# A change to a kernel

A Trainium2 kernel in Tile for eight cores. Each change is traced through the code before it is run; then its result is given, and at the end why.

## The inputs

From the reference program:

~~~python
kernel_name = 'mk_adaln_d2_jaxref_r8_d86b5f'
~~~

The reference program's inputs, by name, type and shape, before any split over the cores:

~~~text
L0_attn_x: bfloat16 [8, 512, 128]
L0_attn_w_qkv: bfloat16 [384, 128]
L0_attn_w_out: bfloat16 [128, 128]
L0_ffn_gate_kernel: bfloat16 [128, 8]
L0_ffn_w0_kernel: bfloat16 [8, 128, 256]
L0_ffn_w1_kernel: bfloat16 [8, 128, 256]
L0_ffn_wo_kernel: bfloat16 [8, 256, 128]
L0_c: bfloat16 [8, 128]
L0_wmod: bfloat16 [128, 768]
L1_attn_ln_g: bfloat16 [128]
L1_attn_ln_b: bfloat16 [128]
L1_attn_W_hidden: bfloat16 [128, 512]
L1_attn_b_hidden: bfloat16 [512]
L1_attn_W_qk: bfloat16 [128, 256]
L1_attn_b_qk: bfloat16 [256]
L1_attn_os_gamma: bfloat16 [2, 256]
L1_attn_os_beta: bfloat16 [2, 256]
L1_attn_W_out: bfloat16 [256, 128]
L1_attn_b_out: bfloat16 [128]
L1_ffn_w1: bfloat16 [8, 128, 512]
L1_ffn_b1: bfloat16 [8, 512]
L1_ffn_w2: bfloat16 [8, 512, 128]
L1_ffn_b2: bfloat16 [8, 128]
L1_c: bfloat16 [8, 128]
L1_wmod: bfloat16 [128, 768]
~~~

## The kernel

This version passes the check below. Parts that the changes do not touch are left out, as marked.

~~~python
import contextlib
import ml_dtypes
import numpy as np
import concourse.bass as bass
from concourse import mybir
F32 = mybir.dt.float32
BF = mybir.dt.bfloat16
I32 = mybir.dt.int32
ALU = mybir.AluOpType
ACTF = mybir.ActivationFunctionType
AX = mybir.AxisListType
ET = mybir.EngineType
PSUM = bass.MemoryType.PSUM
CORES = ("core_a", "core_b", "hbm")
NCORES = 8
S = 512
D = 128
NH = 16
NE = 8
EPS = 1e-5
SHIFT = 73.0
DEN_FLOOR = 1e-37
RD_LIMIT = 1e32
NT = S // 128
CT = 2
W = CT * 128
NCH = NT // CT
def input_shard_spec():
    return {
        "L0_attn_x": (CORES, None, None),
        "L0_c": (CORES, None),
        "L1_c": (CORES, None),
        "L1_ffn_w1": (CORES, None, None),
        "L1_ffn_b1": (CORES, None),
        "L1_ffn_w2": (CORES, None, None),
        "L1_ffn_b2": (CORES, None),
    }
# ... lines 38 to 47 left out
    block = (col[:, None] // 8 == swap[None, :] // 8).astype(np.float32)
# ... lines 49 to 61 left out
def kernel(tc, ins, outs):
# ... lines 63 to 68 left out
    V, A, P, G = nc.vector, nc.scalar, nc.tensor, nc.gpsimd
    with (
        tc.tile_pool(name="cst", bufs=1) as cst,
        tc.tile_pool(name="wk", bufs=3) as wk,
        tc.tile_pool(name="pp", bufs=6) as pp,
        tc.tile_pool(name="sp6", bufs=4) as sp6,
        tc.tile_pool(name="wk2", bufs=2) as wk2,
        tc.tile_pool(name="wk1", bufs=1) as wk1,
        contextlib.ExitStack() as stack,
    ):
        ps0_stack = contextlib.ExitStack()
        ps0 = ps0_stack.enter_context(tc.tile_pool(name="ps0", bufs=1, space=PSUM))
        early = [ps0.tile([128, 512], F32, name="early%d" % i) for i in range(8)]
        def sb(shape, dt, name):
            return cst.tile(shape, dt, name=name)
        def bank(shape, name, dt=F32):
            return psP.tile(shape, dt, name=name, tag="P")
# ... lines 86 to 117 left out
        wh = sb([128, 512], BF, "wh")
# ... lines 119 to 121 left out
        brow = sb([1, 512 + 256 + 512], BF, "brow")
# ... lines 123 to 134 left out
        fw1 = sb([128, 512], BF, "fw1")
# ... lines 136 to 139 left out
        one = sb([1, W], BF, "one")
# ... lines 141 to 154 left out
        def ln_stats(src, nt):
            st = wk.tile([128, nt, 6], F32, name="st", tag="st")
            mv = wk.tile([128, nt, 2], F32, name="mv", tag="mv")
            for i in range(nt):
                V.bn_stats(st[:, i, :], src[:, i, :])
            for i in range(nt):
                V.bn_aggr(mv[:, i, :], st[:, i, :])
            ve = wk.tile([128, nt], F32, name="ve", tag="ve")
            V.tensor_scalar_add(ve[:], mv[:, :, 1], EPS)
            rs = wk.tile([128, nt], F32, name="rs", tag="rs")
            G.tensor_tensor(rs[:], ve[:], neg_half[:, 0:nt], ALU.pow)
            return mv, rs
        def normalize(dst, src, mv, rs, nt):
            for i in range(nt):
                V.tensor_scalar(dst[:, i, :], src[:, i, :], mv[:, i, 0:1], rs[:, i : i + 1], ALU.subtract, ALU.mult)
        def transposes(tp, src, nt):
            for i in range(nt):
                P.transpose(tp[:, i, :], src[:, i, :], ident)
            return tp.rearrange("p t c -> p (t c)")
        def transpose_to(src, nt, name):
            return transposes(bank([128, nt, 128], name, BF)[:], src, nt)
        def mod_cols(ps, l, slots):
            for k, s in enumerate(slots):
                for hl in range(2):
                    P.matmul(
                        ps[:, k : k + 1], wm[:, l, s * D : (s + 1) * D], sc_hl[:, hl, l : l + 1], start=hl == 0, stop=hl == 1
                    )
# ... lines 182 to 191 left out
        def rope(ps, dst, ch):
            rp = wk1.tile([128, 2, W], BF, name="rp", tag="rp")
            V.tensor_mul(rp[:], ps, cs[:, ch])
            V.tensor_add(dst[ch][0:64, 0, :], rp[0:64, 0, :], rp[0:64, 1, :])
            V.tensor_add(dst[ch][64:128, 1, :], rp[64:128, 0, :], rp[64:128, 1, :])
        def project(t, ch, ps):
            for r in range(2):
                P.matmul(ps[:, r, :], wqk_t[:, t, r * 128 : (r + 1) * 128], h1t[ch][:])
            return ps
        def mask_q(ch, j):
            for g in range(4):
                h = 4 * g + j
                V.tensor_scalar_mul(qm[ch][j][:, g, :], qh[ch][:, g // 2, :], heads[:, h : h + 1])
        with tc.manual_schedule(engines={ET.Pool, ET.DVE, ET.PE, ET.Activation}):
            wz_ps, wt_ps, tp0, tp1, k0_ps, q0_ps, k1_ps, kn_ps = early
            c_ps = kn_ps
            def dummies(n):
                for _ in range(n):
                    P.matmul(wz_ps[:, 0:256], wz[:, 0:128], wz[:])
# ... lines 211 to 254 left out
            def two(t):
                return t[:].rearrange("p (r w) -> p r w", r=2)
# ... lines 257 to 267 left out
            rp = wk1.tile([128, 2, W], BF, name="rp", tag="rp")
# ... lines 269 to 273 left out
            A.activation(qh[0][64:128, 0, :], q0_ps[0:64, 0:W], ACTF.Square)
            A.activation(qh[0][0:64, 1, :], q0_ps[64:128, 0:W], ACTF.Square)
            P.matmul(wt_ps[:, 0:128], wq_n[:, 2, :], ident)
            A.copy(wv_t[:], wt_ps[:, 0:128])
            for ch in range(NCH):
                A.activation(kh[ch][64:128, 0, :], kscale[64:128, :], ACTF.Copy, scale=kmax[64:128, :])
                A.activation(kh[ch][0:64, 1, :], kscale[0:64, :], ACTF.Copy, scale=kmax[0:64, :])
            mask_q(0, 0)
            rope(two(k1_ps), kh, 1)
            v_ps = kn_ps[:].rearrange("p (t d) -> p t d", t=NT)
            for t in range(NT):
                P.matmul(v_ps[:, t, :], h1t[t // CT][:, (t % CT) * 128 : (t % CT + 1) * 128], wv_t[:])
            dummies(3)
# ... lines 287 to 293 left out
        ps_stack = contextlib.ExitStack()
        psS = ps_stack.enter_context(tc.tile_pool(name="psS", bufs=3, space=PSUM, reuse_waits="tile"))
        psP = ps_stack.enter_context(tc.tile_pool(name="psP", bufs=2, space=PSUM, reuse_waits="tile"))
        mb = sb([128, 8], F32, "mb")
        wot = sb([128, D], BF, "wot")
        wo_g = [sb([128, 4, D], BF, "wo_g%d" % e) for e in range(0, NE, 2)]
        fw2_g = sb([128, 4, D], BF, "fw2_g")
        wout_g = sb([128, 2, D], BF, "wout_g")
# ... lines 302 to 304 left out
        scb = sb([128, 2, 2, 128], BF, "scb")
        x_mid = [sb([128, CT, D], F32, "x_mid_%d" % ch) for ch in range(NCH)]
        x_2 = [sb([128, CT, D], F32, "x_2_%d" % ch) for ch in range(NCH)]
        x_2p = [sb([128, CT, D], F32, "x_2p_%d" % ch) for ch in range(NCH)]
        x_3 = [sb([128, CT, D], F32, "x_3_%d" % ch) for ch in range(NCH)]
# ... lines 310 to 312 left out
        ot = [sb([128, W], BF, "ot%d" % ch) for ch in range(NCH)]
        h2t = [sb([128, W], BF, "h2t%d" % ch) for ch in range(NCH)]
        hw = [[sb([128, 2, W], BF, "hw%d_%d" % (ch, e)) for e in range(0, NE, 2)] for ch in range(NCH)]
        rd_max = sb([128, NCH], F32, "rd_max")
        rd_t = [sb([128, W], F32, "rd%d" % ch) for ch in range(NCH)]
        wgt = [sb([128, CT, 8], BF, "wgt%d" % ch) for ch in range(NCH)]
        gt = [[sb([128, 2, W], BF, "gt%d_%d" % (ch, e)) for e in range(NE)] for ch in range(NCH)]
        bad = sb([128, NCH], BF, "bad")
        flag = sb([1, 1], I32, "flag")
        def gate_floor(dst, src, tmp, half):
            V.tensor_scalar_max(tmp[0], src, 0.25)
            V.scalar_tensor_tensor(tmp[0], src, -1.0, tmp[0], ALU.mult, ALU.max)
            V.tensor_scalar(tmp[1], src, 0.0, 1.0 if half else 2.0, ALU.is_ge, ALU.mult)
            V.scalar_tensor_tensor(dst, tmp[1], -0.5 if half else -1.0, tmp[0], ALU.add, ALU.mult)
        def prep_cols():
            ps = bank([128, 8], "mb_ps")
            mod_cols(ps, 0, (2, 3, 4))
            mod_cols(ps[:, 3:5], 1, (3, 4))
            for l in range(2):
                P.matmul(ps[:, 5 + l : 6 + l], lnrow[:, l, :], one[:, 0:1])
            V.tensor_copy(mb[:, 0:7], ps[:, 0:7])
            V.tensor_scalar_add(mb[:, 2:3], mb[:, 2:3], 1.0)
            V.tensor_scalar_add(mb[:, 4:5], mb[:, 4:5], 1.0)
            tmp = wk.tile([128, 2], F32, name="gtmp", tag="gtmp")
            gate_floor(mb[:, 0:1], mb[:, 0:1], (tmp[:, 0:1], tmp[:, 1:2]), False)
            wo_s = sb([128, D], BF, "wo_s")
            V.tensor_scalar_mul(wo_s[:], wo_n[:], mb[:, 0:1])
            yield
            ps = bank([128, D], "wot_ps")
            P.matmul(ps[:], wo_s[:], ident)
            V.tensor_copy(wot[:], ps[:])
        def prep_rows():
            V.tensor_copy(scb[:], sc_hl[:].unsqueeze(3).to_broadcast([128, 2, 2, 128]))
            wmr = wm[:].rearrange("p l (s d) -> p l s d", s=6)
            ps = bank([128, 4, D], "mr_ps")
            for hl in range(2):
                P.matmul(ps[:, 0:3, :], scb[:, hl, 1, :], wmr[:, 1, 0:3, :], start=hl == 0, stop=hl == 1)
            yield
            for hl in range(2):
                P.matmul(ps[:, 3, :], scb[:, hl, 1, :], wmr[:, 1, 5, :], start=hl == 0, stop=hl == 1)
            V.tensor_copy(rowp[:, 0, :], ps[:, 0, :])
            V.tensor_scalar_add(rowp[:, 1, :], ps[:, 1, :], 1.0)
            gsrc = sb([128, 3, D], F32, "gsrc")
            gtmp = sb([128, 2, 3, D], F32, "grow_tmp")
            V.tensor_copy(gsrc[:, 0:2, :], ps[:, 2:4, :])
            gate_floor(grow[:, 0:2, :], gsrc[:, 0:2, :], (gtmp[:, 0, 0:2], gtmp[:, 1, 0:2]), False)
            yield
            ps = bank([128, D], "mr_ps2")
            for hl in range(2):
                P.matmul(ps[:], scb[:, hl, 0, :], wmr[:, 0, 5, :], start=hl == 0, stop=hl == 1)
            V.tensor_copy(gsrc[:, 2, :], ps[:])
            gate_floor(grow[:, 2, :], gsrc[:, 2, :], (gtmp[:, 0, 2], gtmp[:, 1, 2]), True)
            for e in range(0, NE * 2, 4):
                G.tensor_mul(wo_g[e // 4][:], wo[:, e : e + 4, :], grow[:, 2:3, :].to_broadcast([128, 4, D]))
            G.tensor_mul(wout_g[:], wout[:], grow[:, 0:1, :].to_broadcast([128, 2, D]))
            G.tensor_mul(gbias[:], bo_r[:], grow[:, 0:2, :])
            G.tensor_mul(fw2_g[:], fw2[:], grow[:, 1:2, :].to_broadcast([128, 4, D]))
        def prep_q(ch):
            ps = project(0, ch, bank([128, 2, W], "q_ps1"))
            rope(ps[:], qh, ch)
            G.tensor_mul(qh[ch][64:128, 0, :], qh[ch][0:64, 0, :], qh[ch][0:64, 0, :])
            G.tensor_mul(qh[ch][0:64, 1, :], qh[ch][64:128, 1, :], qh[ch][64:128, 1, :])
            for j in range(4):
                yield
                mask_q(ch, j)
        def heat(ps, n):
            for _ in range(n):
                P.matmul(ps, wz[:, 0:128], wz[:, 0 : ps.shape[-1]])
        pv = [None] * NCH
        def scores(ch, j, kc):
            sp = psS.tile([128, 4, W], F32, name="sp", tag="S")
            for g in range(4):
                for c in range(4):
                    P.matmul(
                        sp[32 * c : 32 * c + 32, g, :],
                        kh[kc // CT][:, g // 2, (kc % CT) * 128 + 32 * c : (kc % CT) * 128 + 32 * c + 32],
                        qm[ch][j][:, g, :],
                        tile_position=(0, 32 * c),
                    )
            return sp
        def exp(sp):
            pt = pp.tile([128, 4, W], BF, name="pt", tag="pt")
            A.activation(pt[:], sp[:], ACTF.Exp)
            return pt
        def values(ch, j, kc, pt):
            first, last = j == 0 and kc == 0, j == 3 and kc == NT - 1
            if first:
                pv[ch] = bank([128, 2, W], "pv%d" % ch)
                for g in range(4):
                    P.matmul(
                        pv[ch][32 * g : 32 * g + 32, 1, :], one[:, 0:32], tiny[:],
                        start=True, stop=False, tile_position=(0, 32 * g), skip_group_check=True,
                    )
            for n in range(2):
                for g in range(4):
                    wts = vm[j][:, kc, 32 * g : 32 * g + 32] if n == 0 else ones_j[:, j, :]
                    P.matmul(
                        pv[ch][32 * g : 32 * g + 32, n, :], wts, pt[:, g, :],
                        start=False, stop=last, tile_position=(0, 32 * g), skip_group_check=True,
                    )
        def finish_attention(ch):
            rd = rd_t[ch]
            for i in range(CT):
                o = slice(i * 128, (i + 1) * 128)
                V.reciprocal(rd[:, o], pv[ch][:, 1, o])
                V.tensor_mul(ot[ch][:, o], pv[ch][:, 0, o], rd[:, o])
        def check_sums(ch):
            V.reduce_max(rd_max[:, ch : ch + 1], rd_t[ch][:], axis=AX.X)
            V.tensor_scalar(bad[:, ch : ch + 1], rd_max[:, ch : ch + 1], RD_LIMIT, None, ALU.is_gt)
        def l0_front(ch, warm_up=0):
            ts = slice(ch * CT, (ch + 1) * CT)
            op = bank([128, CT, D], "op")
            heat(op[:].rearrange("p t d -> p (t d)"), warm_up)
            for i in range(CT):
                P.matmul(op[:, i, :], ot[ch][:, i * 128 : (i + 1) * 128], wot[:])
            V.tensor_add(x_mid[ch][:], op[:], x_b[:, ts, :])
            mv, rs = ln_stats(x_mid[ch][:], CT)
            yield
            xn = wk.tile([128, CT, D], BF, name="xn2", tag="xn")
            normalize(xn, x_mid[ch][:], mv, rs, CT)
            yield
            tp = bank([128, CT * 64], "tp2")
            heat(tp[:], 2 * warm_up)
            tp = transposes(tp[:].bitcast(BF).rearrange("p (t c) -> p t c", t=CT), xn, CT)
            yield
            V.tensor_scalar(h2t[ch][:], tp, mb[:, 2:3], mb[:, 1:2], ALU.mult, ALU.add)
            yield
            lp = bank([128, 256], "lp")
            heat(lp[:], warm_up // 2)
            lp = lp[:, 0 : CT * NE].rearrange("p (t n) -> p t n", t=CT)
            for i in range(CT):
                P.matmul(lp[:, i, :], h2t[ch][:, i * 128 : (i + 1) * 128], gate_w[:])
            yield
            lg = lg16[:, ts, :]
            V.tensor_copy(lg[:, :, 0:8], lp)
            top = wk.tile([128, CT, 8], F32, name="top", tag="top")
            rep = wk.tile([128, CT, 16], F32, name="rep", tag="rep")
            for i in range(CT):
                V.max(top[:, i, :], lg[:, i, 0:8])
            mid = wk.tile([128, CT], F32, name="mid", tag="mid")
            V.tensor_add(mid[:], top[:, :, 0], top[:, :, 1])
            ex = wk.tile([128, CT, 8], F32, name="ex", tag="ex")
            V.scalar_tensor_tensor(
                ex[:], mid[:].unsqueeze(2).to_broadcast([128, CT, 8]), -0.5, lg[:, :, 0:8], ALU.mult, ALU.add
            )
            V.tensor_copy(mr_vals[:, ts, 0:2], top[:, :, 0:2])
            for i in range(CT):
                V.match_replace(rep[:, i, :], mr_vals[:, ch * CT + i, :], lg[:, i, :], 3.0e38)
            msk = wk.tile([128, CT, 8], F32, name="msk", tag="msk")
            V.tensor_scalar(msk[:], rep[:, :, 0:8], 2.0e38, None, ALU.is_ge)
            yield
            A.activation(ex[:], ex[:], ACTF.Tanh)
            yield
            V.scalar_tensor_tensor(wgt[ch][:], ex[:], 1.0, msk[:], ALU.add, ALU.mult)
        def weigh(ch, small=False, warm_up=0):
            n = 2 if small else 4
            for e0 in range(0, NE, n):
                bc = bank([128, 2, W], "bc") if small else psS.tile([128, 4, W], F32, name="bc", tag="S")
                heat(bc[:, 0, :], warm_up if e0 == 0 else 0)
                for e in range(n):
                    for i in range(CT):
                        P.matmul(
                            bc[:, e, i * 128 : (i + 1) * 128],
                            wgt[ch][:, i, e0 + e : e0 + e + 1].to_broadcast([128, 128]),
                            ident,
                        )
                for e in range(0, n, 2):
                    V.tensor_mul(
                        hw[ch][(e0 + e) // 2][:], bc[:, e : e + 2, :],
                        h2t[ch][:].unsqueeze(1).to_broadcast([128, 2, W]),
                    )
                yield
        ab_t, s_t, yp_t = {}, {}, {}
        def hid(ch, e, warm_up=0):
            ab = psS.tile([128, 2, 512], F32, name="ab", tag="S")
            heat(ab[:, 0, 0:256], warm_up)
            for c in range(2):
                P.matmul(ab[:, 0, c * W : (c + 1) * W], w0[:, e, c * 128 : (c + 1) * 128], h2t[ch][:])
            for c in range(2):
                P.matmul(ab[:, 1, c * W : (c + 1) * W], w1[:, e, c * 128 : (c + 1) * 128], hw[ch][e // 2][:, e % 2, :])
            ab_t[ch, e] = ab
        def act(ch, e, copy=False):
            ab = ab_t.pop((ch, e))
            s = sp6.tile([128, 2 * W], BF, name="s", tag="s")
            A.activation(s[:], ab[:, 0, :], ACTF.Silu)
            b = ab[:, 1, :]
            if copy:
                bs = sp6.tile([128, 2 * W], BF, name="bs", tag="bs")
                A.copy(bs[:], b)
                b = bs[:]
            s_t[ch, e] = s[:], b, copy
        def mul(ch, e):
            s, b, copy = s_t.pop((ch, e))
            (G if copy else V).tensor_mul(gt[ch][e][:].rearrange("p c w -> p (c w)"), s, b)
        def down(ch, e):
            if e == 0:
                yp_t[ch] = bank([128, CT, D], "yp")
            for c in range(2):
                for i in range(CT):
                    P.matmul(
                        yp_t[ch][:, i, :], gt[ch][e][:, c, i * 128 : (i + 1) * 128], wo_g[e // 2][:, 2 * (e % 2) + c, :],
                        start=e == 0 and c == 0 and i == 0, stop=e == NE - 1 and c == 1, skip_group_check=True,
                    )
            if e == NE - 1:
                V.tensor_add(x_2[ch][:], yp_t[ch][:], x_mid[ch][:])
        def experts_loop(ch):
            for e0 in (0, 4):
                hx = wk1.tile([128, 4, W], BF, name="ex_hw", tag="ex_hw")
                gx = wk1.tile([128, 4, 2 * W], BF, name="ex_gx", tag="ex_gx")
                for e in (0, 2):
                    V.tensor_copy(hx[:, e : e + 2, :], hw[ch][(e0 + e) // 2][:])
                with tc.For_i(0, 4) as e:
                    ab = psS.tile([128, 2, 512], F32, name="ex_ab", tag="S")
                    for k, (w, h) in enumerate(((w0, h2t[ch][:]), (w1, hx[:, bass.ds(e, 1), :].squeeze(1)))):
                        for c in range(2):
                            P.matmul(
                                ab[:, k, c * W : (c + 1) * W],
                                w[:, bass.ds(e + e0, 1), c * 128 : (c + 1) * 128].squeeze(1), h,
                            )
                    s = wk1.tile([128, 512], BF, name="ex_s1", tag="ex_s1")
                    A.activation(s[:], ab[:, 0, :], ACTF.Silu)
                    V.tensor_mul(gx[:, bass.ds(e, 1), :].squeeze(1), s[:], ab[:, 1, :])
                for e in range(4):
                    V.tensor_copy(gt[ch][e0 + e][:].rearrange("p c w -> p (c w)"), gx[:, e, :])
        def exact_attention():
            on = cst.tile([128, NT, D], BF, name="ex_on")
            qx = cst.tile([128, NT, 2, 128], BF, name="ex_qx")
            kx = cst.tile([128, 2, S], BF, name="ex_kx")
            for ch in range(NCH):
                for i in range(CT):
                    V.tensor_copy(qx[:, ch * CT + i, :, :], qh[ch][:, :, i * 128 : (i + 1) * 128])
                V.tensor_copy(kx[:, :, ch * W : (ch + 1) * W], kh[ch][:])
            V.tensor_add(vd[:], vm[0][:], vm[1][:])
            for j in (2, 3):
                V.tensor_add(vd[:], vd[:], vm[j][:])
            with tc.For_i(0, 2) as hf, tc.For_i(0, 8) as h8, tc.For_i(0, NT) as t:
                cols = bass.ds(hf * 64 + h8 * 8, 8)
                q1 = wk1.tile([128, 128], BF, name="ex_q", tag="ex_q")
                V.tensor_scalar_mul(
                    q1[:], qx[:, bass.ds(t, 1), bass.ds(hf, 1), :].squeeze(1).squeeze(1), heads[:, bass.ds(hf * 8 + h8, 1)]
                )
                sp = psS.tile([128, 1024], F32, name="ex_s", tag="S")
                P.matmul(sp[:, 0:S], q1[:], kx[:, bass.ds(hf, 1), :].squeeze(1))
                mx = wk.tile([128, 1], F32, name="ex_mx", tag="ex_mx")
                V.reduce_max(mx[:], sp[:, 0:S], axis=AX.X)
                V.tensor_scalar_mul(mx[:], mx[:], -1.0)
                pe = wk1.tile([128, NT, 128], BF, name="ex_p", tag="ex_p")
                den = wk.tile([128, 1], F32, name="ex_den", tag="ex_den")
                A.activation(
                    pe[:].rearrange("p t c -> p (t c)"), sp[:, 0:S], ACTF.Exp, bias=mx[:], accum_out=den[:]
                )
                tp = transpose_to(pe, NT, "ex_t")
                pT = wk1.tile([128, S], BF, name="ex_pT", tag="ex_pT")
                V.tensor_copy(pT[:], tp)
                os = bank([128, 8], "ex_o")
                for kc in range(NT):
                    P.matmul(os[:], pT[:, kc * 128 : (kc + 1) * 128], vd[:, kc, cols], start=kc == 0, stop=kc == NT - 1)
                V.reciprocal(den[:], den[:])
                V.tensor_scalar_mul(on[:, bass.ds(t, 1), cols].squeeze(1), os[:], den[:])
            for ch in range(NCH):
                V.tensor_copy(ot[ch][:], transpose_to(on[:, ch * CT : (ch + 1) * CT, :], CT, "ex_ot"))
        def l1_front(ch, warm_up=4):
            mv, rs = ln_stats(x_2[ch][:], CT)
            hh = wk.tile([128, CT, D], F32, name="hh", tag="hh")
            for i in range(CT):
                V.scalar_tensor_tensor(
                    hh[:, i, :], x_2[ch][:, i, :], mv[:, i, 0:1], rowp[:, 1, :], ALU.subtract, ALU.mult
                )
            yield
            for i in range(CT):
                V.scalar_tensor_tensor(hh[:, i, :], hh[:, i, :], rs[:, i : i + 1], rowp[:, 0, :], ALU.mult, ALU.add)
            mv, rs = ln_stats(hh, CT)
            yield
            xn = wk.tile([128, CT, D], BF, name="xn4", tag="xn")
            normalize(xn, hh, mv, rs, CT)
            qp = psS.tile([128, 2, CT, 256], F32, name="qp", tag="S")[:, 0]
            hp = psS.tile([128, 4, W], F32, name="hp", tag="S")
            heat(qp[:, 0, :], warm_up)
            for i in range(CT):
                P.matmul(
                    qp[:, i, :], one[:, 0:128], brow[:, 512:768], start=i == 0, stop=False, skip_group_check=True
                )
            for c in range(4):
                P.matmul(
                    hp[:, c, :], brow[:, c * 128 : (c + 1) * 128], one[:, 0:W],
                    start=c % 2 == 0, stop=False, skip_group_check=True,
                )
            tp = transpose_to(xn, CT, "tp4")
            yield
            n4t = wk2.tile([128, W], BF, name="n4t", tag="n4t")
            V.tensor_scalar(n4t[:], tp, mb[:, 5:6], mb[:, 6:7], ALU.mult, ALU.add)
            for i in range(CT):
                P.matmul(
                    qp[:, i, :], n4t[:, i * 128 : (i + 1) * 128], wqk[:], start=False, stop=True, skip_group_check=True
                )
            for c in range(4):
                P.matmul(
                    hp[:, c, :], wh[:, c * 128 : (c + 1) * 128], n4t[:], start=False, stop=True, skip_group_check=True
                )
            qs = wk2.tile([128, CT, 256], BF, name="qs", tag="qs")
            A.activation(qs[:], qp, ACTF.Silu)
            hs = wk2.tile([128, 4, W], BF, name="hs", tag="hs")
            A.activation(hs[:], hp[:], ACTF.Silu)
            yield
            for i in range(CT):
                V.tensor_mul(q_all[ch][i][:], qs[:, i : i + 1, :].to_broadcast([128, 2, 256]), osg[:])
            for i in range(CT):
                V.tensor_add(q_all[ch][i][:], q_all[ch][i][:], osb[:])
            yield
            V.tensor_mul(u_all[ch][:], hs[:, 0:2, :], hs[:, 2:4, :])
            hr = wk2.tile([128, CT, D], F32, name="hr", tag="hr")
            G.tensor_mul(hr[:], hh[:], grow[:, 0:1, :].to_broadcast([128, CT, D]))
            G.tensor_add(hr[:], hr[:], gbias[:, 0:1, :].to_broadcast([128, CT, D]))
            G.tensor_add(x_2p[ch][:], hr[:], x_2[ch][:])
        def run(gen):
            for _ in gen:
                pass
        def advance(gen):
            next(gen, None)
        with tc.manual_schedule(engines={ET.PE, ET.Activation}):
            steps = [(ch, j, kc) for ch in range(NCH) for j in range(4) for kc in range(NT)]
            per = 4 * NT
            prep = {}
            pc, pr, pq, fr, wg = prep_cols(), prep_rows(), prep_q(1), l0_front(0), weigh(0, small=True)
            for i, gens in {
                3: [pq], 6: [pq], 7: [pc], 9: [pr], 10: [pr, pq], 11: [pc], 13: [pr], per: [pq], per + 4: [pq],
                per + 2: [fr], per + 3: [fr], per + 5: [fr, fr], per + 6: [fr, fr], per + 9: [fr, fr], per + 10: [wg],
                per + 11: [wg], per + 12: [wg], per + 13: [wg],
            }.items():
                prep[i] = gens
            ahead = 3
            sp = {i: scores(*steps[i]) for i in range(ahead)}
            for i, (ch, j, kc) in enumerate(steps):
                pt = exp(sp.pop(i))
                if i + ahead < len(steps):
                    sp[i + ahead] = scores(*steps[i + ahead])
                if i == len(steps) - 1:
                    for g in (pc, pr, pq, fr, wg):
                        run(g)
                    A.activation(warm[:, 1:2], warm[:, 0:1], ACTF.Silu)
                    hid(0, 0)
                values(ch, j, kc, pt)
                if (i + 1) % per == 0:
                    finish_attention(ch)
                if i + 1 == per:
                    check_sums(ch)
                for g in prep.get(i, ()):
                    advance(g)
        with tc.manual_schedule(engines={ET.PE, ET.Activation, ET.Pool, ET.DVE}):
            f = l0_front(1, warm_up=5)
            hid(0, 1)
            hid(0, 2)
            act(0, 0, copy=True)
            mul(0, 0)
            act(0, 1)
            act(0, 2, copy=True)
            mul(0, 2)
            check_sums(1)
            hid(0, 3, 2)
            advance(f)
            act(0, 3)
            mul(0, 1)
            hid(0, 4, 2)
            act(0, 4, copy=True)
            advance(f)
            advance(f)
            mul(0, 4)
            mul(0, 3)
            advance(f)
            hid(0, 5)
            act(0, 5)
            advance(f)
            fl_ps = bank([1, 1], "fl_ps")
            for ch in range(NCH):
                P.matmul(fl_ps[:], ones_col[:], bad[:, ch : ch + 1], start=ch == 0, stop=ch == NCH - 1)
            hid(0, 6, 3)
            mul(0, 5)
            advance(f)
            advance(f)
            act(0, 6, copy=True)
            mul(0, 6)
            run(f)
            hid(0, 7, 4)
            act(0, 7)
            V.tensor_copy(flag[:], fl_ps[:])
            redo = nc.values_load(
                flag[0:1, 0:1], engines=[ET.Pool, ET.Activation, ET.PE, ET.DVE, ET.SP], min_val=0, max_val=256
            )
            mul(0, 7)
        with tc.If(redo != 0, preferred_fallthrough_block=False):
            exact_attention()
            run(l0_front(0))
            run(weigh(0))
            experts_loop(0)
            run(l0_front(1))
        with tc.manual_schedule(engines={ET.PE, ET.Activation, ET.Pool, ET.DVE}):
            run(weigh(1, warm_up=4))
            f = l1_front(0)
            hid(1, 0)
            act(1, 0)
            for e in range(4):
                down(0, e)
            hid(1, 1)
            act(1, 1, copy=True)
            for e in range(4, NE - 1):
                down(0, e)
            hid(1, 2)
            act(1, 2, copy=True)
            mul(1, 0)
            mul(1, 1)
            mul(1, 2)
            down(0, NE - 1)
            hid(1, 3)
            act(1, 3)
            advance(f)
            mul(1, 3)
            down(1, 0)
            hid(1, 4)
            act(1, 4)
            hid(1, 5)
            act(1, 5)
            mul(1, 4)
            down(1, 1)
            hid(1, 6)
            act(1, 6)
            mul(1, 5)
            down(1, 2)
            hid(1, 7)
            act(1, 7)
            mul(1, 6)
            down(1, 3)
            down(1, 4)
            mul(1, 7)
            advance(f)
            down(1, 5)
            down(1, 6)
            down(1, 7)
            f1 = l1_front(1, warm_up=6)
            advance(f1)
            advance(f)
            advance(f1)
            advance(f)
            advance(f1)
            advance(f1)
            advance(f1)
            run(f)
            run(f1)
            A.activation(warm[:, 2:3], warm[:, 1:2], ACTF.Exp)
            sim = psS.tile([128, 2, 512], F32, name="sim", tag="S")
            for dc in range(2):
                for t in range(NT):
                    P.matmul(
                        sim[:, dc, 0:256], q_all[t // CT][t % CT][:, 0, dc * 128 : (dc + 1) * 128], q_all[t // CT][t % CT][:, 1, :],
                        start=t == 0, stop=t == NT - 1,
                    )
            mx = wk.tile([128, 2], F32, name="mx")
            V.reduce_max(mx[:], sim[:, :, 0:256], axis=AX.X)
            V.tensor_scalar_mul(mx[:], mx[:], -1.0 / S)
            es = wk1.tile([128, 2, 256], F32, name="es")
            zs = wk.tile([128, 2], F32, name="zs")
            for dc in range(2):
                A.activation(
                    es[:, dc, :], sim[:, dc, 0:256], ACTF.Exp, scale=1.0 / S, bias=mx[:, dc : dc + 1],
                    accum_out=zs[:, dc : dc + 1],
                )
            A.activation(warm[:, 3:4], warm[:, 2:3], ACTF.Gelu_apprx_tanh)
            rz = wk.tile([128, 2], F32, name="rz")
            V.reciprocal(rz[:], zs[:])
            wout_r = sb([128, 2, D], BF, "wout_r")
            for dc in range(2):
                V.tensor_scalar(
                    wout_r[:, dc, :], wout_g[:, dc, :], zs[:, dc : dc + 1], rz[:, dc : dc + 1], ALU.mult, ALU.mult
                )
            ps_stack.close()
            psT = stack.enter_context(tc.tile_pool(name="psT", bufs=4, space=PSUM, reuse_waits="tile"))
            every = [sb([128, NCORES, W], BF, "every%d" % ch) for ch in range(NCH)]
            out_v = out.rearrange("r (p t) d -> p r (t d)", t=NT)
            def l1_tail(ch):
                ts = slice(ch * CT, (ch + 1) * CT)
                op = psT.tile([128, CT, D], F32, name="op2", tag="T")
                for i in range(CT):
                    for c in range(2):
                        o = i * 128
                        P.matmul(op[:, i, :], u_all[ch][:, c, o : o + 128], wout_r[:, c, :], start=c == 0, stop=c == 1)
                V.tensor_add(x_3[ch][:], op[:], x_2p[ch][:])
                mv, rs = ln_stats(x_3[ch][:], CT)
                yield
                xr = wk2.tile([128, CT, D], F32, name="xr", tag="xr")
                G.tensor_add(xr[:], x_3[ch][:], gbias[:, 1:2, :].to_broadcast([128, CT, D]))
                xn = wk.tile([128, CT, D], BF, name="xn5", tag="xn")
                normalize(xn, x_3[ch][:], mv, rs, CT)
                fp = [psT.tile([128, 2, W], F32, name="fp%d" % k, tag="F") for k in range(2)]
                heat(fp[0][:, 0, :], 8)
                for c in range(4):
                    P.matmul(
                        fp[c // 2][:, c % 2, :], brow[:, 768 + c * 128 : 768 + (c + 1) * 128], one[:, 0:W],
                        start=c % 2 == 0, stop=False, skip_group_check=True,
                    )
                yield
                tp = psT.tile([128, CT, 128], BF, name="tp5", tag="T")
                tp = transposes(tp[:], xn, CT)
                h5t = wk2.tile([128, W], BF, name="h5t", tag="n4t")
                V.tensor_scalar(h5t[:], tp, mb[:, 4:5], mb[:, 3:4], ALU.mult, ALU.add)
                yield
                ge = [wk.tile([128, 2, W], BF, name="ge%d" % k, tag="ge%d" % k) for k in range(2)]
                for c in range(4):
                    P.matmul(
                        fp[c // 2][:, c % 2, :], fw1[:, c * 128 : (c + 1) * 128], h5t[:],
                        start=False, stop=True, skip_group_check=True,
                    )
                    if c % 2:
                        A.activation(ge[c // 2][:], fp[c // 2][:], ACTF.Gelu_apprx_tanh)
                yield
                yp = psT.tile([128, CT, D], F32, name="yp2", tag="T")
                for c in range(4):
                    for i in range(CT):
                        P.matmul(
                            yp[:, i, :], ge[c // 2][:, c % 2, i * 128 : (i + 1) * 128], fw2_g[:, c, :],
                            start=c == 0 and i == 0, stop=c == 3, skip_group_check=True,
                        )
                V.tensor_add(res[ch][:].rearrange("p (t d) -> p t d", t=CT), yp[:], xr[:])
            tails = [l1_tail(ch) for ch in range(NCH)]
            for k in (0, 1, 0, 0, 1, 0, 1, 1, 0, 1):
                advance(tails[k])
        with tc.collective(replica_groups=[list(range(NCORES))], shared_outs=[e[:] for e in every], sems=NCH) as cc:
            incs = []
# ... lines 839 to 848 left out
~~~

## The check

Each version is built for the chip and then run in the instruction-level simulator with its race detector on. The run must end, and the outputs must be finite and agree with the reference within bounds. A version can fail by a data race, a semaphore race, a deadlock, NaN or inf, wrong values, a read of memory that it has not written, or a refusal by the build. The simulator fills memory that was never written with NaN and refuses most reads of bytes that still belong to an earlier tile. Tile gives a tile its slot at its first write; tiles of one tag take their slots in the order in which the code first writes them, while other ready work may be reordered; a deadlock over slots is found when the kernel is built.

## Change 1, to the kernel above

~~~diff
--- before.py
+++ after.py
@@ -294,7 +294,7 @@
         ps_stack = contextlib.ExitStack()
         psS = ps_stack.enter_context(tc.tile_pool(name="psS", bufs=3, space=PSUM, reuse_waits="tile"))
         psP = ps_stack.enter_context(tc.tile_pool(name="psP", bufs=2, space=PSUM, reuse_waits="tile"))
-        mb = sb([128, 8], F32, "mb")
+        mb = sb([128, 16], F32, "mb")
         wot = sb([128, D], BF, "wot")
         wo_g = [sb([128, 4, D], BF, "wo_g%d" % e) for e in range(0, NE, 2)]
         fw2_g = sb([128, 4, D], BF, "fw2_g")
@@ -325,12 +325,15 @@
             V.tensor_scalar(tmp[1], src, 0.0, 1.0 if half else 2.0, ALU.is_ge, ALU.mult)
             V.scalar_tensor_tensor(dst, tmp[1], -0.5 if half else -1.0, tmp[0], ALU.add, ALU.mult)
         def prep_cols():
-            ps = bank([128, 8], "mb_ps")
+            ps = bank([128, 16], "mb_ps")
             mod_cols(ps, 0, (2, 3, 4))
             mod_cols(ps[:, 3:5], 1, (3, 4))
             for l in range(2):
                 P.matmul(ps[:, 5 + l : 6 + l], lnrow[:, l, :], one[:, 0:1])
-            V.tensor_copy(mb[:, 0:7], ps[:, 0:7])
+            for k in range(8):
+                o = k * 128 if k < 4 else 768 + (k - 4) * 128
+                P.matmul(ps[:, 7 + k : 8 + k], brow[:, o : o + 128], one[:, 0:1])
+            V.tensor_copy(mb[:, 0:15], ps[:, 0:15])
             V.tensor_scalar_add(mb[:, 2:3], mb[:, 2:3], 1.0)
             V.tensor_scalar_add(mb[:, 4:5], mb[:, 4:5], 1.0)
             tmp = wk.tile([128, 2], F32, name="gtmp", tag="gtmp")
@@ -419,7 +422,7 @@
         def check_sums(ch):
             V.reduce_max(rd_max[:, ch : ch + 1], rd_t[ch][:], axis=AX.X)
             V.tensor_scalar(bad[:, ch : ch + 1], rd_max[:, ch : ch + 1], RD_LIMIT, None, ALU.is_gt)
-        def l0_front(ch, warm_up=0):
+        def l0_front(ch, acts=False, warm_up=0):
             ts = slice(ch * CT, (ch + 1) * CT)
             op = bank([128, CT, D], "op")
             heat(op[:].rearrange("p t d -> p (t d)"), warm_up)
@@ -435,7 +438,10 @@
             heat(tp[:], 2 * warm_up)
             tp = transposes(tp[:].bitcast(BF).rearrange("p (t c) -> p t c", t=CT), xn, CT)
             yield
-            V.tensor_scalar(h2t[ch][:], tp, mb[:, 2:3], mb[:, 1:2], ALU.mult, ALU.add)
+            if acts:
+                A.activation(h2t[ch][:], tp, ACTF.Identity, scale=mb[:, 2:3], bias=mb[:, 1:2])
+            else:
+                V.tensor_scalar(h2t[ch][:], tp, mb[:, 2:3], mb[:, 1:2], ALU.mult, ALU.add)
             yield
             lp = bank([128, 256], "lp")
             heat(lp[:], warm_up // 2)
@@ -464,7 +470,7 @@
             A.activation(ex[:], ex[:], ACTF.Tanh)
             yield
             V.scalar_tensor_tensor(wgt[ch][:], ex[:], 1.0, msk[:], ALU.add, ALU.mult)
-        def weigh(ch, small=False, warm_up=0):
+        def weigh(ch, small=False, acts=False, warm_up=0):
             n = 2 if small else 4
             for e0 in range(0, NE, n):
                 bc = bank([128, 2, W], "bc") if small else psS.tile([128, 4, W], F32, name="bc", tag="S")
@@ -477,8 +483,13 @@
                             ident,
                         )
                 for e in range(0, n, 2):
+                    src = bc[:, e : e + 2, :]
+                    if acts and e0:
+                        bcs = sp6.tile([128, 2, W], BF, name="bcs", tag="bs")
+                        A.copy(bcs[:], src)
+                        src = bcs[:]
                     V.tensor_mul(
-                        hw[ch][(e0 + e) // 2][:], bc[:, e : e + 2, :],
+                        hw[ch][(e0 + e) // 2][:], src,
                         h2t[ch][:].unsqueeze(1).to_broadcast([128, 2, W]),
                     )
                 yield
@@ -500,21 +511,21 @@
                 bs = sp6.tile([128, 2 * W], BF, name="bs", tag="bs")
                 A.copy(bs[:], b)
                 b = bs[:]
-            s_t[ch, e] = s[:], b, copy
-        def mul(ch, e):
-            s, b, copy = s_t.pop((ch, e))
-            (G if copy else V).tensor_mul(gt[ch][e][:].rearrange("p c w -> p (c w)"), s, b)
-        def down(ch, e):
-            if e == 0:
+            s_t[ch, e] = s[:], b
+        def mul(ch, e, eng=V):
+            s, b = s_t.pop((ch, e))
+            eng.tensor_mul(gt[ch][e][:].rearrange("p c w -> p (c w)"), s, b)
+        def down(ch, e, first=False, last=False):
+            if first and ch not in yp_t:
                 yp_t[ch] = bank([128, CT, D], "yp")
             for c in range(2):
                 for i in range(CT):
                     P.matmul(
                         yp_t[ch][:, i, :], gt[ch][e][:, c, i * 128 : (i + 1) * 128], wo_g[e // 2][:, 2 * (e % 2) + c, :],
-                        start=e == 0 and c == 0 and i == 0, stop=e == NE - 1 and c == 1, skip_group_check=True,
+                        start=first and c == 0 and i == 0, stop=last and c == 1, skip_group_check=True,
                     )
-            if e == NE - 1:
-                V.tensor_add(x_2[ch][:], yp_t[ch][:], x_mid[ch][:])
+        def add_experts(ch):
+            V.tensor_add(x_2[ch][:], yp_t[ch][:], x_mid[ch][:])
         def experts_loop(ch):
             for e0 in (0, 4):
                 hx = wk1.tile([128, 4, W], BF, name="ex_hw", tag="ex_hw")
@@ -561,7 +572,7 @@
                 A.activation(
                     pe[:].rearrange("p t c -> p (t c)"), sp[:, 0:S], ACTF.Exp, bias=mx[:], accum_out=den[:]
                 )
-                tp = transpose_to(pe, NT, "ex_t")
+                tp = transposes(psS.tile([128, NT, 128], BF, name="ex_t", tag="S")[:], pe, NT)
                 pT = wk1.tile([128, S], BF, name="ex_pT", tag="ex_pT")
                 V.tensor_copy(pT[:], tp)
                 os = bank([128, 8], "ex_o")
@@ -592,11 +603,6 @@
                 P.matmul(
                     qp[:, i, :], one[:, 0:128], brow[:, 512:768], start=i == 0, stop=False, skip_group_check=True
                 )
-            for c in range(4):
-                P.matmul(
-                    hp[:, c, :], brow[:, c * 128 : (c + 1) * 128], one[:, 0:W],
-                    start=c % 2 == 0, stop=False, skip_group_check=True,
-                )
             tp = transpose_to(xn, CT, "tp4")
             yield
             n4t = wk2.tile([128, W], BF, name="n4t", tag="n4t")
@@ -606,13 +612,12 @@
                     qp[:, i, :], n4t[:, i * 128 : (i + 1) * 128], wqk[:], start=False, stop=True, skip_group_check=True
                 )
             for c in range(4):
-                P.matmul(
-                    hp[:, c, :], wh[:, c * 128 : (c + 1) * 128], n4t[:], start=False, stop=True, skip_group_check=True
-                )
+                P.matmul(hp[:, c, :], wh[:, c * 128 : (c + 1) * 128], n4t[:])
             qs = wk2.tile([128, CT, 256], BF, name="qs", tag="qs")
             A.activation(qs[:], qp, ACTF.Silu)
             hs = wk2.tile([128, 4, W], BF, name="hs", tag="hs")
-            A.activation(hs[:], hp[:], ACTF.Silu)
+            for c in range(4):
+                A.activation(hs[:, c, :], hp[:, c, :], ACTF.Silu, bias=mb[:, 7 + c : 8 + c])
             yield
             for i in range(CT):
                 V.tensor_mul(q_all[ch][i][:], qs[:, i : i + 1, :].to_broadcast([128, 2, 256]), osg[:])
@@ -636,7 +641,7 @@
             pc, pr, pq, fr, wg = prep_cols(), prep_rows(), prep_q(1), l0_front(0), weigh(0, small=True)
             for i, gens in {
                 3: [pq], 6: [pq], 7: [pc], 9: [pr], 10: [pr, pq], 11: [pc], 13: [pr], per: [pq], per + 4: [pq],
-                per + 2: [fr], per + 3: [fr], per + 5: [fr, fr], per + 6: [fr, fr], per + 9: [fr, fr], per + 10: [wg],
+                per + 2: [fr], per + 3: [fr], per + 5: [fr, fr], per + 7: [fr, fr], per + 10: [fr, fr, wg],
                 per + 11: [wg], per + 12: [wg], per + 13: [wg],
             }.items():
                 prep[i] = gens
@@ -647,8 +652,6 @@
                 if i + ahead < len(steps):
                     sp[i + ahead] = scores(*steps[i + ahead])
                 if i == len(steps) - 1:
-                    for g in (pc, pr, pq, fr, wg):
-                        run(g)
                     A.activation(warm[:, 1:2], warm[:, 0:1], ACTF.Silu)
                     hid(0, 0)
                 values(ch, j, kc, pt)
@@ -659,104 +662,109 @@
                 for g in prep.get(i, ()):
                     advance(g)
         with tc.manual_schedule(engines={ET.PE, ET.Activation, ET.Pool, ET.DVE}):
-            f = l0_front(1, warm_up=5)
+            f = l0_front(1, acts=True, warm_up=4)
             hid(0, 1)
             hid(0, 2)
             act(0, 0, copy=True)
-            mul(0, 0)
-            act(0, 1)
+            mul(0, 0, G)
+            act(0, 1, copy=True)
             act(0, 2, copy=True)
-            mul(0, 2)
+            mul(0, 2, G)
+            hid(0, 3)
             check_sums(1)
-            hid(0, 3, 2)
-            advance(f)
-            act(0, 3)
+            advance(f)
+            hid(0, 4)
+            act(0, 3, copy=True)
             mul(0, 1)
-            hid(0, 4, 2)
+            mul(0, 3)
+            down(0, 0, first=True)
+            hid(0, 5)
             act(0, 4, copy=True)
-            advance(f)
-            advance(f)
-            mul(0, 4)
-            mul(0, 3)
-            advance(f)
-            hid(0, 5)
-            act(0, 5)
+            down(0, 2)
+            down(0, 1)
             advance(f)
             fl_ps = bank([1, 1], "fl_ps")
             for ch in range(NCH):
                 P.matmul(fl_ps[:], ones_col[:], bad[:, ch : ch + 1], start=ch == 0, stop=ch == NCH - 1)
-            hid(0, 6, 3)
-            mul(0, 5)
-            advance(f)
-            advance(f)
-            act(0, 6, copy=True)
-            mul(0, 6)
-            run(f)
-            hid(0, 7, 4)
-            act(0, 7)
             V.tensor_copy(flag[:], fl_ps[:])
+            advance(f)
+            mul(0, 4, G)
+            advance(f)
+            act(0, 5, copy=True)
+            hid(0, 6)
+            advance(f)
+            down(0, 3)
+            hid(0, 7)
             redo = nc.values_load(
                 flag[0:1, 0:1], engines=[ET.Pool, ET.Activation, ET.PE, ET.DVE, ET.SP], min_val=0, max_val=256
             )
+            mul(0, 5)
+            advance(f)
+            act(0, 6)
+            advance(f)
+            act(0, 7, copy=True)
+            mul(0, 6)
+            run(f)
             mul(0, 7)
+            for e in (4, 5, 6, 7):
+                down(0, e, last=e == 7)
         with tc.If(redo != 0, preferred_fallthrough_block=False):
             exact_attention()
             run(l0_front(0))
             run(weigh(0))
             experts_loop(0)
             run(l0_front(1))
+            for e in range(NE):
+                down(0, e, first=e == 0, last=e == NE - 1)
         with tc.manual_schedule(engines={ET.PE, ET.Activation, ET.Pool, ET.DVE}):
-            run(weigh(1, warm_up=4))
+            run(weigh(1, acts=True))
             f = l1_front(0)
+            add_experts(0)
             hid(1, 0)
-            act(1, 0)
-            for e in range(4):
-                down(0, e)
+            act(1, 0, copy=True)
+            mul(1, 0, G)
             hid(1, 1)
             act(1, 1, copy=True)
-            for e in range(4, NE - 1):
-                down(0, e)
+            mul(1, 1)
             hid(1, 2)
             act(1, 2, copy=True)
-            mul(1, 0)
-            mul(1, 1)
-            mul(1, 2)
-            down(0, NE - 1)
+            mul(1, 2, G)
+            advance(f)
             hid(1, 3)
-            act(1, 3)
-            advance(f)
+            act(1, 3, copy=True)
+            down(1, 0, first=True)
             mul(1, 3)
-            down(1, 0)
             hid(1, 4)
-            act(1, 4)
+            down(1, 1)
+            act(1, 4, copy=True)
+            mul(1, 4)
             hid(1, 5)
-            act(1, 5)
-            mul(1, 4)
-            down(1, 1)
+            down(1, 3)
+            act(1, 5, copy=True)
+            mul(1, 5)
+            advance(f)
             hid(1, 6)
+            down(1, 2)
             act(1, 6)
-            mul(1, 5)
-            down(1, 2)
+            mul(1, 6)
             hid(1, 7)
+            down(1, 4)
             act(1, 7)
-            mul(1, 6)
-            down(1, 3)
-            down(1, 4)
             mul(1, 7)
-            advance(f)
-            down(1, 5)
-            down(1, 6)
-            down(1, 7)
-            f1 = l1_front(1, warm_up=6)
+            for e in (5, 6, 7):
+                down(1, e, last=e == 7)
+            add_experts(1)
+            f1 = l1_front(1, warm_up=4)
             advance(f1)
             advance(f)
             advance(f1)
             advance(f)
             advance(f1)
             advance(f1)
+            advance(f)
             advance(f1)
+            run(f1)
             run(f)
-            run(f1)
             A.activation(warm[:, 2:3], warm[:, 1:2], ACTF.Exp)
             sim = psS.tile([128, 2, 512], F32, name="sim", tag="S")
             for dc in range(2):
@@ -790,6 +798,8 @@
             def l1_tail(ch):
                 ts = slice(ch * CT, (ch + 1) * CT)
                 op = psT.tile([128, CT, D], F32, name="op2", tag="T")
+                if ch == 0:
+                    heat(op[:].rearrange("p t d -> p (t d)"), 12)
                 for i in range(CT):
                     for c in range(2):
                         o = i * 128
@@ -801,27 +811,19 @@
                 G.tensor_add(xr[:], x_3[ch][:], gbias[:, 1:2, :].to_broadcast([128, CT, D]))
                 xn = wk.tile([128, CT, D], BF, name="xn5", tag="xn")
                 normalize(xn, x_3[ch][:], mv, rs, CT)
-                fp = [psT.tile([128, 2, W], F32, name="fp%d" % k, tag="F") for k in range(2)]
-                heat(fp[0][:, 0, :], 8)
-                for c in range(4):
-                    P.matmul(
-                        fp[c // 2][:, c % 2, :], brow[:, 768 + c * 128 : 768 + (c + 1) * 128], one[:, 0:W],
-                        start=c % 2 == 0, stop=False, skip_group_check=True,
-                    )
                 yield
                 tp = psT.tile([128, CT, 128], BF, name="tp5", tag="T")
                 tp = transposes(tp[:], xn, CT)
                 h5t = wk2.tile([128, W], BF, name="h5t", tag="n4t")
                 V.tensor_scalar(h5t[:], tp, mb[:, 4:5], mb[:, 3:4], ALU.mult, ALU.add)
                 yield
+                fp = [psT.tile([128, 2, W], F32, name="fp%d" % k, tag="F") for k in range(2)]
                 ge = [wk.tile([128, 2, W], BF, name="ge%d" % k, tag="ge%d" % k) for k in range(2)]
                 for c in range(4):
-                    P.matmul(
-                        fp[c // 2][:, c % 2, :], fw1[:, c * 128 : (c + 1) * 128], h5t[:],
-                        start=False, stop=True, skip_group_check=True,
+                    P.matmul(fp[c // 2][:, c % 2, :], fw1[:, c * 128 : (c + 1) * 128], h5t[:])
+                    A.activation(
+                        ge[c // 2][:, c % 2, :], fp[c // 2][:, c % 2, :], ACTF.Gelu_apprx_tanh, bias=mb[:, 11 + c : 12 + c]
                     )
-                    if c % 2:
-                        A.activation(ge[c // 2][:], fp[c // 2][:], ACTF.Gelu_apprx_tanh)
                 yield
                 yp = psT.tile([128, CT, D], F32, name="yp2", tag="T")
                 for c in range(4):
~~~

### Trace

1. Hunks in order.
 - `mb` and `mb_ps` widen to 16 columns, and eight K=1 matmuls fill columns 7 to 14 from `brow`.
 - `l0_front` gains `acts` (h2t on ScalarE), and `weigh` gains `acts` (bf16 copy under tag "bs").
 - `mul` takes an engine. `down` takes `first`/`last`, and `add_experts` is split off.
 - `ex_t` moves from tag P to tag S.
 - The bias matmuls into `hp` and `fp` go; biases come from `mb`.
 - The prep table changes and the final `run(g)` loop goes.
 - The order around the If changes, so `yp_t[0]` is now live across it. `op2` gets heat.

2. `prep_cols`: o takes 0, 128, 256, 384, then 768, 896, 1024, 1152. The last slice ends at 1280 = 512+256+512, the width of `brow`. Each matmul has K=1, M=128, N=1, and both operands sit on one partition in BF. Are columns 0 to 14 all written before `V.tensor_copy(mb[:, 0:15], ps[:, 0:15])`? Slots (2,3,4) give 0–2, (3,4) give 3–4, `lnrow` gives 5–6 and the loop gives 7–14. Each `start` clears bits of the bank, not data, as the Trainium skill's PSUM page states. The hl pair of each column finishes before the next column starts, so earlier sums stay. The loads of `brow` are left out, but the old code read the same ranges of that tile.

3. Do the generators finish without `run(g)`?
 - `pc` has one yield, advanced at 7 and 11.
 - `pr` has two yields, advanced at 9, 10 and 13.
 - `pq` needs five advances: 3, 6, 10, 16, 20. Scores for (1,3,0) are step 28, issued at i=25, after mask 3 at 20; (1,2,0) is issued at 21, after mask 2 at 16.
 - `fr` has seven yields and needs eight advances: 18, 19, 21 twice, 23 twice, 26 twice. The eighth writes `wgt[0]`.
 - `wg` does all its work in four advances: 26 (after `fr, fr`), 27, 28, 29.
 `hid(0, 0)` comes at i=31, after all four `hw[0]` tiles. Nothing is left unfinished.

4. PSUM tag P during attention has two slots. `pv[1]` holds one. The other passes op (18), tp2 (21, read by h2t in the same step), lp (23, read by the sixth advance) and bc (26 to 29, each read by `tensor_mul`). No third tile is live at once.

5. Second schedule, tag S (3 slots of 4096 bytes). hid 0, 1, 2 fill the slots. act 0, 1, 2 copy both halves out before hid 3, whose slot is that of tile 0. hid 4 follows act 1, hid 5 follows act 2, hid 6 follows act 3 and hid 7 follows act 4. Every release is emitted earlier. Tag "s" has 4 buffers: mul 0, mul 1, mul 2 and mul 3 free four slots for act 4 to act 7; all precede. Tag "bs" likewise skips only act 6, and act 7's copy takes the slot of bs 3, whose mul is done.

6. Tag P there: the first `advance(f)` writes op and frees it with the add. `down(0, 0, first=True)` takes `yp_t[0]` and keeps it. Could `fl_ps`, tp2 and lp starve? `V.tensor_copy(flag[:], fl_ps[:])` is emitted before the advance that writes tp2; the fourth advance reads tp2 before the fifth writes lp; the sixth reads lp. One slot suffices. All four engines are held in emission order, and each dependency points backwards in that order, so no cycle arises.

7. Accumulation order 0, 2, 1, 3, 4…7: `mul(0, 1)` and `mul(0, 3)` precede their downs, and `mul(0, 2, G)` was earlier. Only e=0, c=0, i=0 starts; i=1 finds cleared bits and overwrites. No other matmul shares that bank. GpSimd gets only copied tiles: (0,0), (0,2), (0,4), (1,0), (1,2) all have `copy=True`, so Pool never touches PSUM.

8. The If body: with `yp_t[0]` live, one P slot is left. `ex_t` now lies in S, so the loop holds only `ex_o` in P. The `ex_ot` tiles and op, tp2, lp follow one at a time. `down(0, e, first=e == 0)` finds ch in `yp_t` and restarts the same tile. Could the scheduler, unpinned here, place i=1 ahead of the starting i=0? Both wait on the same `gt` tile and the code emits i=0 first; nothing printed would move i=1 ahead. The branch runs only when a denominator check trips.

9. `A.activation(h2t..., ACTF.Identity, scale=mb[:, 2:3], bias=mb[:, 1:2])` computes scale·in + bias on a PSUM read, as the Trainium skill's ScalarE page gives it: the same formula as the vector form. In `weigh`, `bcs` holds bf16 weights times identity, so the copy to BF loses nothing; its 1024 bytes equal those of `bs`.

10. Third schedule. `add_experts(0)` precedes the first advance of the lazy generator `f`. Downs of chunk 1 run 0, 1, 3, 2, 4, 5, 6, 7, each after its mul; `yp_t[1]` takes P after `yp_t[0]` is read. `l1_front` has five yields: f gets #1, #2, then #3, #4, #5 and run; f1 gets five and run. S first writes are qp0, hp0, qp1, hp1; hp1 needs qp0 free, which `A.activation(qs[:], qp, ...)` in f #4 ensures. `mv`/`rs` live sets stay within 3 buffers.

11. `hp[:, c, :]` is now one complete matmul per c, two per bank. The second start leaves the first half's data intact, and no later accumulation depends on its bits. Bias column 7+c holds `brow` chunk c by feature, which matches the output partition. In `l1_tail`, does the matmul for c=1 collide with ScalarE reading c=0 in that bank? Tile serializes two engines on one bank of a tensor, so it waits. Columns 11+c hold chunks 768+128c.

12. `psT`: T takes 4 banks and F takes 4, eight in all. fp first writes total four F tiles. The list gives each tail five advances for four yields. The heat on `op2` is overwritten by each column group's `start=c == 0`, and heat's width 256 fits `wz`.

13. Forecast: no fault was found. The riskiest new access is `yp_t[0]` held across the flag test and the If with two P slots. Moving `ex_t` to `psS` and reading `fl_ps` before tp2 is written close it. The version is expected to pass.

Verdict before the run: it passes the check (chance of passing: 87 in 100).

### Result

The version passed the check.

## Why change 1 passed

A near version deadlocked:

~~~text
concourse.bass_interp.DeadlockException: Deadlock detected!
Tile ex_t_1716 (needed by I-1670, BassTileLoopBlock from kernel.py::559) is waiting for a slot of tag 'P' of pool 'psP' (bufs=2); only 1 of that tag's slots is held (by yp_1536), but this control-flow block can't start until as many are free as its body uses.
If the tiles on a line above must be live at the same time, raise bufs= for their tag or give some of them another tag.
Core 0, ins I-1731, InstMatmult from kernel.py::172 deadlocked waiting for instruction I-1729, InstTensorScalarPtr from kernel.py::582 to complete in instruction I-1731
[cut]
~~~

From that version to this one:

~~~diff
--- before.py
+++ after.py
@@ -573,5 +573,5 @@
                     pe[:].rearrange("p t c -> p (t c)"), sp[:, 0:S], ACTF.Exp, bias=mx[:], accum_out=den[:]
                 )
-                tp = transpose_to(pe, NT, "ex_t")
+                tp = transposes(psS.tile([128, NT, 128], BF, name="ex_t", tag="S")[:], pe, NT)
                 pT = wk1.tile([128, S], BF, name="ex_pT", tag="ex_pT")
                 V.tensor_copy(pT[:], tp)
~~~

The tightest place is tag P, with two slots in `psP`. `down(0, 0, first=True)` now runs before the If, and `add_experts(0)` reads `yp_t[0]` only after it. One P slot is therefore held through the whole If, and one is left.

In the near version the attention loop's body used two P tiles, `ex_t` through `transpose_to` and `ex_o`. Its message states the rule: a control-flow block that does not use the held tile itself cannot start until as many slots are free as its body uses, here with one held "by yp_1536". The holder is written again inside the If by `down` and read after it by `add_experts(0)`, so waiting could not free the slot. The build found this, although the branch is the rare one.

The line that differs, `transposes(psS.tile([128, NT, 128], BF, name="ex_t", tag="S")[:], pe, NT)`, leaves `ex_o` alone in P. Tag S then carries `ex_s` and `ex_t` on three slots. `ex_t` needs 1024 bytes per partition of a 4096-byte slot. The chunk-0 `ab` tiles have their last reads before the If: `act` copies both halves, or, for expert 6, `mul(0, 6)` reads the bank. Outside that loop, `ex_ot`, `op`, `tp2` and `lp` take the single P slot in turn.

The old kernel kept both `transpose_to` and `ex_o` in P safely because its first `down(0, e)` came after the If.

On a chip. No chip run of this version is shown, and a pass in the simulator leaves that open.

The trace in hindsight. The forecast was right. Step 8 decided it: "With `yp_t[0]` live, one P slot is left", and `ex_t` now lies in S. It counted live tiles; the message adds that the block must find its whole body's slots free before it starts.

Step 5 is false in "takes the slot of bs 3". The bf16 copies come from experts 0, 1, 2, 3, 4, 5 and 7, so act 7's is the seventh; on four buffers it needs three of the earlier tiles released, not bs 3 in particular. `mul(0, 0, G)`, `mul(0, 2, G)` and `mul(0, 1)` are emitted earlier, so nothing changes.

Step 8's order of the i=0 and i=1 matmuls inside the If rested on a guess, and steps 2 and 9 leaned on left-out set-up of `brow` and `ident`. The pass settles that the build finds no slot deadlock. Whether the check's run entered the rare branch is not shown.

To carry over. When a change keeps a pool tile live across an If or loop, take each control-flow body inside that does not use that tile itself, in a branch that rarely runs too, add the held slots of the tile's tag to all the slots that the body uses, and compare the sum with `bufs`.
